# A change to a kernel

A Trainium2 kernel in Tile for eight cores. Each change is traced through the code before it is run; then its result is given, and at the end why.

## The inputs

From the reference program:

~~~python
kernel_name = 'mk_xattn_ffn_d2_seqx_r4_dc2b4e'
~~~

The reference program's inputs, by name, type and shape, before any split over the cores:

~~~text
x: bfloat16 [8, 256, 256]
ctx_1024: bfloat16 [8, 256, 256]
L0_xattn_Wq: bfloat16 [256, 256]
L0_xattn_bq: bfloat16 [256]
L0_xattn_Wk: bfloat16 [256, 256]
L0_xattn_bk: bfloat16 [256]
L0_xattn_Wv: bfloat16 [256, 256]
L0_xattn_bv: bfloat16 [256]
L0_xattn_Wo: bfloat16 [256, 256]
L0_xattn_bo: bfloat16 [256]
L0_ffn_router_weight: bfloat16 [8, 256]
L0_ffn_w1: bfloat16 [8, 512, 256]
L0_ffn_w2: bfloat16 [8, 256, 256]
L1_xattn_Wq: bfloat16 [256, 256]
L1_xattn_bq: bfloat16 [256]
L1_xattn_Wk: bfloat16 [256, 256]
L1_xattn_bk: bfloat16 [256]
L1_xattn_Wv: bfloat16 [256, 256]
L1_xattn_bv: bfloat16 [256]
L1_ffn_router_w: bfloat16 [8, 256]
L1_ffn_actor_w1: bfloat16 [50, 256]
L1_ffn_actor_b1: bfloat16 [50]
L1_ffn_actor_w2: bfloat16 [6, 50]
L1_ffn_actor_b2: bfloat16 [6]
L1_ffn_gate_w: bfloat16 [8, 672, 256]
L1_ffn_up_w: bfloat16 [8, 672, 256]
L1_ffn_down_w: bfloat16 [8, 256, 672]
~~~

## The kernel

This version passes the check below.

~~~python
import concourse.bass as bass
from concourse import mybir
from concourse.masks import make_identity
BF = mybir.dt.bfloat16
H16 = mybir.dt.float16
F = mybir.dt.float32
A = mybir.ActivationFunctionType
AX = mybir.AxisListType
OP = mybir.AluOpType
EPS = 1e-5
RG = [list(range(8))]
def input_shard_spec():
    b = ("core_a", "core_b", "hbm")
    return {"x": (b, None, None), "ctx_1024": (b, None, None)}
def kernel(tc, ins, outs):
    nc = tc.nc
    from contextlib import ExitStack
    with ExitStack() as es:
        cst = es.enter_context(tc.sbuf_pool(name="cst", bufs=1))
        class Stream:
            pass
        S = []
        for t in range(2):
            st = Stream()
            st.t = t
            st.wk = es.enter_context(tc.sbuf_pool(name=f"wk{t}", bufs=1))
            st.wk4 = es.enter_context(tc.sbuf_pool(name=f"wq{t}", bufs=5))
            st.lg = es.enter_context(tc.psum_pool(name=f"plg{t}", bufs=1))
            S.append(st)
        U = [es.enter_context(tc.psum_pool(name=f"pun{i}", bufs=1)) for i in range(4)]
        tr = es.enter_context(tc.psum_pool(name="ptr", bufs=1))
        pfl = es.enter_context(tc.psum_pool(name="pfl", bufs=1))
        es.enter_context(tc.manual_schedule())
        busy = [None, None]
        used = [0, 0, 0, 0, 0]
        def bank(pool, name, dt=F):
            if isinstance(pool, int):
                own = [0, 1] if pool == 0 else [2, 3]
                if busy[1 - pool] is None:
                    own = [0, 1, 2, 3]
                i = min(own, key=lambda j: used[j])
                used[4] += 1
                used[i] = used[4]
                pool = U[i]
            return pool.tile([128, 512 if dt == F else 1024], dt, tag="b", name=name)
        def full(name):
            ap = ins[name]
            return ap[tuple(slice(None) for _ in ap.shape)]
        def fl2(ap):
            return ap.rearrange("p a b -> p (a b)")
        W = {}
        P0, P1 = "L0_xattn_", "L1_xattn_"
        def mkw(key, eng):
            W[key] = cst.tile([128, 3, 256], BF, name=key)
            eng.memset(W[key][:, 2, :], 0.0)
        def loadw(key, bias, eng, eng2):
            t = W[key]
            eng.dma_start(out=t[:, 0:2, :], in_=full(key).rearrange("(k p) n -> p k n", p=128))
            eng2.dma_start(out=t[0:1, 2, :], in_=full(bias).unsqueeze(0))
        zer = cst.tile([128, 128], H16, name="zer")
        nc.vector.memset(zer[:], 1.0)
        def fill(n, cols=128):
            flb = bank(pfl, "flb")
            for _ in range(n):
                nc.tensor.matmul(flb[:, 0:cols], zer[:], zer[:, 0:cols], start=True, stop=True, skip_group_check=True)
        ident = cst.tile([128, 128], H16, name="ident")
        make_identity(nc, ident[:])
        xb = cst.tile([128, 2, 256], BF, name="xb")
        ctxT = cst.tile([128, 2, 256], BF, name="ctxT")
        nc.sync.dma_start_transpose(out=ctxT[:], in_=full("ctx_1024").rearrange("o s h -> (o s) h"))
        nc.scalar.dma_start(out=xb[:], in_=full("x").rearrange("o (t p) h -> p (o t) h", p=128))
        for k in ("Wk", "Wq", "Wv", "Wo"):
            mkw(P0 + k, nc.gpsimd)
        loadw(P0 + "Wk", P0 + "bk", nc.scalar, nc.gpsimd)
        loadw(P0 + "Wq", P0 + "bq", nc.scalar, nc.gpsimd)
        loadw(P0 + "Wv", P0 + "bv", nc.sync, nc.gpsimd)
        loadw(P0 + "Wo", P0 + "bo", nc.sync, nc.gpsimd)
        ones = cst.tile([128, 256], BF, name="ones")
        mhalf = cst.tile([128, 1], F, name="mhalf")
        nc.vector.memset(mhalf[:], -0.5)
        QW, KW, KT, VA = {}, {}, {}, {}
        for l in range(2):
            KW[l] = cst.tile([128, 3, 16, 32], BF, name=f"WkP{l}")
            QW[l] = cst.tile([128, 3, 16, 32], BF, name=f"WqP{l}")
        nc.vector.memset(KW[0][:], 0.0)
        nc.vector.memset(QW[0][:], 0.0)
        nc.vector.memset(ones[:], 1.0)
        w1T, w2T, gT, uT, dT = [], [], [], [], []
        w1f = full("L0_ffn_w1").rearrange("e i h -> (e i) h")
        w2f = full("L0_ffn_w2").rearrange("e h i -> (e h) i")
        gf = full("L1_ffn_gate_w").rearrange("e i h -> (e i) h")
        uf = full("L1_ffn_up_w").rearrange("e i h -> (e i) h")
        df = full("L1_ffn_down_w").rearrange("e h i -> (e h) i")
        def ldT(lst, name, shape, src):
            t = cst.tile(shape, BF, name=f"{name}{len(lst)}")
            nc.sync.dma_start_transpose(out=t[:], in_=src)
            lst.append(t)
        for c in range(4):
            ldT(w1T, "w1T", [128, 2, 1024], w1f[c * 1024:(c + 1) * 1024, :])
            if c % 2 == 0:
                ldT(w2T, "w2T", [128, 2, 1024], w2f[c * 512:c * 512 + 1024, :])
        for c in range(4):
            ldT(gT, "gT", [128, 2, 1344], gf[c * 1344:(c + 1) * 1344, :])
            ldT(uT, "uT", [128, 2, 1344], uf[c * 1344:(c + 1) * 1344, :])
            ldT(dT, "dT", [128, 5, 512], df[c * 512:(c + 1) * 512, 0:640])
        def prep_pads(l, eng, nm):
            dst = (KW if nm == "k" else QW)[l]
            eng.tensor_copy(dst[:, :, :, 0:16], W[f"L{l}_xattn_W{nm}"][:].rearrange("p k (h d) -> p k h d", d=16))
            if l == 0:
                eng.memset(dst[0:1, 2, :, 16:17], 4.0 if nm == "k" else -3.0)
        def kv_k(l, pool, gp, dve=False):
            if gp == 0:
                KT[l] = cst.tile([128, 4, 256], H16, name=f"KT{l}")
            pt = bank(pool, "kps")
            for gi in range(2):
                g = gp * 2 + gi
                for k in range(3):
                    nc.tensor.matmul(pt[:, gi * 256:(gi + 1) * 256], fl2(KW[l][:, k, 4 * g:4 * g + 4, :]), ctxT[:, k, :] if k < 2 else ones[:], start=(k == 0), stop=(k == 2))
                if gi == 0:
                    yield
            o = fl2(KT[l][:, 2 * gp:2 * gp + 2, :])
            if dve:
                nc.vector.tensor_scalar(out=o, in0=pt[:], scalar1=0.25, scalar2=None, op0=OP.mult)
            else:
                nc.scalar.activation(o, pt[:], A.Copy, scale=0.25)
            yield
        def kv_v(l, pool):
            va = VA[l] = cst.tile([128, 2, 16, 17], H16, name=f"VA{l}")
            nc.gpsimd.memset(va[:, :, :, 16:17], 1.0)
            pt = bank(pool, "vps")
            for kb in range(2):
                for k in range(3):
                    nc.tensor.matmul(pt[:, kb * 256:(kb + 1) * 256], ctxT[:, k, kb * 128:(kb + 1) * 128] if k < 2 else ones[:, 0:128], W[f"L{l}_xattn_Wv"][:, k, :], start=(k == 0), stop=(k == 2))
                if kb == 0:
                    yield
            nc.vector.tensor_copy(va[:, :, :, 0:16], pt[:].rearrange("p (k h d) -> p k h d", k=2, d=16))
            yield
        def kv1():
            yield from kv_k(1, pfl, 0, True)
            yield from kv_k(1, pfl, 1, True)
            yield from kv_v(1, pfl)
        tab = ["exp"]
        tiny = cst.tile([128, 1], F, name="tiny")
        def table(name):
            if tab[0] != name:
                nc.scalar.activation(tiny[:], mhalf[:], A.Exp if name == "exp" else A.Silu)
                tab[0] = name
        def evac(o, i, dve):
            if dve:
                nc.vector.tensor_copy(o, i)
            else:
                nc.scalar.activation(o, i, A.Copy)
        def g_ln(s, src, tag, dve=False):
            wk = s.wk
            st = wk.tile([128, 6], F, name="st")
            mv = wk.tile([128, 2], F, name="mv")
            nc.vector.bn_stats(st[:], src)
            nc.vector.bn_aggr(mv[:], st[:])
            rstd = wk.tile([128, 1], F, name="rstd")
            nc.vector.tensor_scalar(out=mv[:, 1:2], in0=mv[:, 1:2], scalar1=EPS, scalar2=None, op0=OP.add)
            nc.gpsimd.tensor_tensor(out=rstd[:], in0=mv[:, 1:2], in1=mhalf[:], op=OP.pow)
            yield 1.4
            xn = wk.tile([128, 256], H16, name="xn")
            nc.vector.tensor_scalar(out=xn[:], in0=src, scalar1=mv[:, 0:1], scalar2=rstd[:], op0=OP.subtract, op1=OP.mult)
            yield 0.4
            pt = bank(tr, "xTps", H16)
            for k in range(2):
                nc.tensor.transpose(pt[:, k * 128:(k + 1) * 128], xn[:, k * 128:(k + 1) * 128], ident[:])
            s.hT = wk.tile([128, 2, 128], H16, name="hT" + tag)
            evac(fl2(s.hT[:]), pt[:, 0:256], dve)
            yield 0.7
        def g_q(l, s):
            qps = bank(tr, "qps")
            for g in range(4):
                for k in range(3):
                    nc.tensor.matmul(qps[:, g * 128:(g + 1) * 128], fl2(QW[l][:, k, 4 * g:4 * g + 4, :]), s.hT[:, k, :] if k < 2 else ones[:, 0:128], start=(k == 0), stop=(k == 2))
            s.q1 = s.wk.tile([128, 4, 128], H16, name="q1")
            nc.scalar.activation(fl2(s.q1[:]), qps[:], A.Copy)
            yield 1.4
        def g_attn(l, s, ahead, side=None):
            ops = s.ops = bank(s.lg, "ops")
            q1, sbs, Es = s.q1, {}, {}
            def scores(b):
                gp, j = b // 4, b % 4
                r = slice(32 * j, 32 * j + 32)
                sb = sbs[b] = bank(s.t, "st")
                for kb in range(2):
                    for gi in range(2):
                        g, c = 2 * gp + gi, (kb * 2 + gi) * 128
                        nc.tensor.matmul(sb[:, c:c + 128], KT[l][r, g, kb * 128:(kb + 1) * 128], q1[r, g, :], start=True, stop=True)
            for b in range(ahead):
                scores(b)
            yield 0.4
            for b in range(8):
                gp, j = b // 4, b % 4
                E = s.wk4.tile([128, 2, 2, 128], H16 if l == 0 else BF, name=f"E{l}")
                nc.scalar.activation(E[:].rearrange("p a b c -> p (a b c)"), sbs[b][:], A.Exp)
                if b + ahead < 8:
                    scores(b + ahead)
                elif side is None and busy[1 - s.t] is None:
                    fill(4)
                if side is not None:
                    next(side, None)
                for gi in range(2):
                    h = 8 * gp + 4 * gi + j
                    for kb in range(2):
                        nc.tensor.matmul(ops[:, h * 17:h * 17 + 17], E[:, kb, gi, :], VA[l][:, kb, h, :], start=(b == 0 and gi == 0 and kb == 0), stop=(kb == 1), skip_group_check=True)
                yield 0.5
        def g_norm(l, s, src, dve=False):
            wk = s.wk
            ov = s.ops[:, 0:272].rearrange("p (h d) -> p h d", d=17)
            rc = wk.tile([128, 16], F, name="rc")
            nc.vector.reciprocal(rc[:], ov[:, :, 16])
            rcb = rc[:].unsqueeze(2).to_broadcast([128, 16, 16])
            xo = wk.tile([128, 256], F, name=f"xo{l}")
            cx = wk.tile([128, 256], H16 if l == 0 else F, name=f"cx{l}")
            nc.vector.tensor_tensor(out=cx[:].rearrange("p (h d) -> p h d", d=16), in0=ov[:, :, 0:16], in1=rcb, op=OP.mult)
            if l == 0:
                yield 0.8
                pt = bank(tr, "cTps", H16)
                for k in range(2):
                    nc.tensor.transpose(pt[:, k * 128:(k + 1) * 128], cx[:, k * 128:(k + 1) * 128], ident[:])
                cT = wk.tile([128, 2, 128], H16, name="cT")
                evac(fl2(cT[:]), pt[:, 0:256], dve)
                yield 0.8
                po = bank(tr, "wops")
                for k in range(3):
                    nc.tensor.matmul(po[:, 0:256], cT[:, k, :] if k < 2 else ones[:, 0:128], W["L0_xattn_Wo"][:, k, :], start=(k == 0), stop=(k == 2))
                nc.vector.tensor_tensor(out=xo[:], in0=po[:, 0:256], in1=src, op=OP.add)
                yield 0.8
            else:
                nc.vector.tensor_tensor(out=xo[:], in0=cx[:], in1=src, op=OP.add)
                yield 0.8
            s.x = xo[:]
        rT, aT, dL = [], {}, []
        tri = cst.tile([128, 8, 8], F, name="tri")
        rwn = cst.tile([8, 2, 256], BF, name="rwn")
        aw1n = cst.tile([50, 256], BF, name="aw1n")
        aw2n = cst.tile([6, 50], BF, name="aw2n")
        dn = cst.tile([128, 2, 8, 32], BF, name="dn")
        identb = cst.tile([128, 128], BF, name="identb")
        b1z = cst.tile([128, 56], BF, name="b1z")
        def loads2():
            g = nc.gpsimd
            g.dma_start(out=rwn[:, 0, :], in_=full("L0_ffn_router_weight"))
            g.dma_start(out=rwn[:, 1, :], in_=full("L1_ffn_router_w"))
            g.dma_start(out=aw1n[:], in_=full("L1_ffn_actor_w1"))
            g.dma_start(out=aw2n[:], in_=full("L1_ffn_actor_w2"))
            for k in "kvq":
                mkw(P1 + "W" + k, g)
                loadw(P1 + "W" + k, P1 + "b" + k, g, g)
            g.memset(tri[:], 0.0)
            for e in range(1, 8):
                g.memset(tri[:, e, 0:e], 1.0)
            g.memset(KW[1][:], 0.0)
            prep_pads(1, g, "k")
            g.memset(QW[1][:], 0.0)
            g.memset(b1z[:], 0.0)
        def loads3():
            g = nc.gpsimd
            prep_pads(1, g, "q")
            for b in range(2):
                g.dma_start(out=dn[:, b], in_=df[:, 640:672].rearrange("(e b p) i -> b p e i", b=2, p=128)[b])
            g.dma_start(out=b1z[0:1, 0:50], in_=full("L1_ffn_actor_b1").unsqueeze(0))
            g.dma_start(out=b1z[0:1, 50:56], in_=full("L1_ffn_actor_b2").unsqueeze(0))
        def prep_router():
            pt = bank(tr, "rwps", BF)
            for l in range(2):
                for k in range(2):
                    nc.tensor.transpose(pt[:, (2 * l + k) * 8:(2 * l + k) * 8 + 8], rwn[:, l, k * 128:(k + 1) * 128], identb[0:8, 0:8])
            for k in range(2):
                nc.tensor.transpose(pt[:, 64 + 64 * k:64 + 64 * k + 50], aw1n[:, k * 128:(k + 1) * 128], identb[0:50, 0:50])
            nc.tensor.transpose(pt[0:50, 256:262], aw2n[:], identb[0:6, 0:6])
            r = cst.tile([128, 4, 8], BF, name="rT")
            nc.vector.tensor_copy(fl2(r[:]), pt[:, 0:32])
            rT.append(r)
            a1 = cst.tile([128, 2, 50], BF, name="a1T")
            nc.vector.tensor_copy(a1[:], pt[:, 64:192].rearrange("p (k a) -> p k a", k=2)[:, :, 0:50])
            a2 = cst.tile([50, 6], BF, name="a2T")
            nc.vector.tensor_scalar(out=a2[:], in0=pt[0:50, 256:262], scalar1=0.5, scalar2=None, op0=OP.mult)
            aT["1"], aT["2"] = a1, a2
        def prep_dl():
            pt = bank(tr, "dlps", BF)
            for gq in range(2):
                for b in range(2):
                    nc.tensor.transpose(pt[:, (gq * 2 + b) * 128:(gq * 2 + b) * 128 + 128], fl2(dn[:, b, 4 * gq:4 * gq + 4, :]), identb[:])
            d = cst.tile([128, 2, 256], BF, name="dL")
            nc.vector.tensor_copy(fl2(d[:]), pt[:, 0:512])
            dL.append(d)
        def g_router(l, s):
            wk, hT = s.wk, s.hT
            lp = bank(tr, "lps")
            for k in range(2):
                nc.tensor.matmul(lp[:, 0:8], hT[:, k, :], rT[0][:, 2 * l + k, :], start=(k == 0), stop=(k == 1))
            lg = wk.tile([128, 8], F, name="lg")
            nc.vector.tensor_copy(lg[:], lp[:, 0:8])
            yield 0
            if l == 1:
                ap = bank(tr, "aps")
                for k in range(2):
                    nc.tensor.matmul(ap[0:50, 0:128], aT["1"][:, k, :], hT[:, k, :], start=(k == 0), stop=False)
                nc.tensor.matmul(ap[0:50, 0:128], b1z[:, 0:50], ones[:, 0:128], start=False, stop=True)
                ax = wk.tile([50, 128], F, name="ax")
                nc.vector.tensor_copy(ax[:], ap[0:50, 0:128])
                a2 = wk.tile([50, 128], F, name="a2")
                nc.gpsimd.tensor_tensor(out=a2[:], in0=ax[:], in1=ax[:], op=OP.mult)
                nc.gpsimd.tensor_scalar(out=a2[:], in0=a2[:], scalar1=0.044715, scalar2=1.0, op0=OP.mult, op1=OP.add)
                nc.gpsimd.tensor_tensor(out=a2[:], in0=a2[:], in1=ax[:], op=OP.mult)
                yield 0
            m8 = wk.tile([128, 1], F, name="m8")
            nc.vector.tensor_reduce(out=m8[:], in_=lg[:], axis=AX.X, op=OP.max)
            gt = wk.tile([128, 8, 8], F, name="gt")
            eq = wk.tile([128, 8, 8], F, name="eq")
            lj = lg[:].unsqueeze(1).to_broadcast([128, 8, 8])
            le = lg[:].unsqueeze(2).to_broadcast([128, 8, 8])
            nc.vector.tensor_tensor(out=gt[:], in0=lj, in1=le, op=OP.is_gt)
            nc.vector.tensor_tensor(out=eq[:], in0=lj, in1=le, op=OP.is_equal)
            nc.gpsimd.tensor_tensor(out=eq[:], in0=eq[:], in1=tri[:], op=OP.mult)
            nc.gpsimd.tensor_tensor(out=gt[:], in0=gt[:], in1=eq[:], op=OP.add)
            ld = wk.tile([128, 8], F, name="ld")
            nc.vector.tensor_scalar(out=ld[:], in0=lg[:], scalar1=m8[:], scalar2=None, op0=OP.subtract)
            th = wk.tile([128, 8], F, name="th")
            nc.scalar.activation(th[:], ld[:], A.Tanh, scale=0.5)
            yield 0
            if l == 1:
                nc.scalar.activation(a2[:], a2[:], A.Tanh, scale=0.7978845608028654)
                ag = wk.tile([50, 128], H16, name="ag")
                nc.vector.scalar_tensor_tensor(out=ag[:], in0=a2[:], scalar=1.0, in1=ax[:], op0=OP.add, op1=OP.mult)
            ex = wk.tile([128, 8], F, name="ex")
            dd = wk.tile([128, 8], F, name="dd")
            nc.vector.tensor_scalar(out=dd[:], in0=th[:], scalar1=-1.0, scalar2=1.0, op0=OP.mult, op1=OP.add)
            nc.vector.reciprocal(dd[:], dd[:])
            nc.vector.scalar_tensor_tensor(out=ex[:], in0=th[:], scalar=1.0, in1=dd[:], op0=OP.add, op1=OP.mult)
            rk = wk.tile([128, 8], F, name="rk")
            nc.vector.tensor_reduce(out=rk[:], in_=gt[:], axis=AX.X, op=OP.add)
            yield 0
            cb = wk.tile([128, 8], F, name="cb")
            sm = wk.tile([128, 1], F, name="sm")
            rsm = wk.tile([128, 1], F, name="rsm")
            sc = wk.tile([128, 8], F, name="sc")
            if l == 0:
                nc.vector.scalar_tensor_tensor(out=cb[:], in0=rk[:], scalar=1.5, in1=ex[:], op0=OP.is_lt, op1=OP.mult)
                nc.vector.tensor_reduce(out=sm[:], in_=cb[:], axis=AX.X, op=OP.add)
            else:
                nc.vector.tensor_reduce(out=sm[:], in_=ex[:], axis=AX.X, op=OP.add)
                ap = bank(tr, "alps")
                nc.tensor.matmul(ap[:, 0:6], ag[:], aT["2"][:], start=True, stop=False)
                nc.tensor.matmul(ap[:, 0:6], ones[:, 0:128], b1z[:, 50:56], start=False, stop=True)
                al = wk.tile([128, 8], F, name="al")
                nc.gpsimd.memset(al[:], -1e30)
                nc.vector.tensor_scalar(out=al[:, 0:6], in0=ap[:, 0:6], scalar1=-30.0, scalar2=30.0, op0=OP.max, op1=OP.min)
                mx = wk.tile([128, 8], F, name="mx")
                mi = wk.tile([128, 8], mybir.dt.uint32, name="mi")
                nc.vector.max(mx[:], al[:])
                nc.vector.max_index(mi[:], mx[:], al[:])
                kf = wk.tile([128, 1], F, name="kf")
                nc.vector.tensor_copy(kf[:], mi[:, 0:1])
                nc.vector.scalar_tensor_tensor(out=cb[:], in0=rk[:], scalar=kf[:], in1=ex[:], op0=OP.is_le, op1=OP.mult)
            nc.vector.reciprocal(rsm[:], sm[:])
            nc.vector.tensor_scalar(out=sc[:], in0=cb[:], scalar1=rsm[:], scalar2=None, op0=OP.mult)
            s.sc = sc
            if l == 1:
                yield 0
                scr = wk.tile([128, 8, 32], H16, name="scr")
                nc.gpsimd.tensor_copy(scr[:], sc[:].unsqueeze(2).to_broadcast([128, 8, 32]))
                yield 0
                bp = bank(tr, "bp")
                for gq in range(2):
                    nc.tensor.matmul(bp[:, gq * 128:gq * 128 + 128], fl2(scr[:, 4 * gq:4 * gq + 4, :]), ident[:], start=True, stop=True)
                s.sbc = wk.tile([128, 256], H16, name="sbc")
                nc.scalar.activation(s.sbc[:], bp[:, 0:256], A.Copy)
        def mgu(l, e, b):
            if l == 0:
                c = (e % 2) * 512 + b * 128
                w = w1T[e // 2]
                return [w[:, k, c:c + 128] for k in range(2)], [w[:, k, c + 256:c + 384] for k in range(2)], w2T[e // 4][:, b, (e % 4) * 256:(e % 4) * 256 + 256]
            c, ei = e // 2, e % 2
            o = ei * 672 + b * 128
            return [gT[c][:, k, o:o + 128] for k in range(2)], [uT[c][:, k, o:o + 128] for k in range(2)], dT[c][:, b, ei * 256:ei * 256 + 256]
        def act(s_, ps, tanh):
            a = s_.wk4.tile([128, 256], H16, name="a")
            s = s_.wk4.tile([128, 256], H16, name="s")
            if not tanh:
                nc.scalar.activation(s[:], ps[:, 0:256], A.Silu)
                nc.vector.tensor_tensor(out=a[:], in0=s[:], in1=ps[:, 256:512], op=OP.mult)
            else:
                nc.scalar.activation(s[:], ps[:, 0:256], A.Tanh, scale=0.5)
                p = s_.wk4.tile([128, 256], H16, name="p")
                nc.vector.scalar_tensor_tensor(out=p[:], in0=s[:], scalar=1.0, in1=ps[:, 0:256], op0=OP.add, op1=OP.mult)
                nc.vector.scalar_tensor_tensor(out=a[:], in0=p[:], scalar=0.5, in1=ps[:, 256:512], op0=OP.mult, op1=OP.mult)
            return a
        def g_units(l, s, dst):
            hT, src = s.hT, s.x
            rg = g_router(l, s)
            next(rg)
            nbk = 2 if l == 0 else 5
            lag = 3
            blocks = [(e, b) for e in range(8) for b in range(nbk)]
            nu = len(blocks) // 2
            acc = s.wk.tile([128, 256], F, name="acc")
            As, wss = {}, {}
            y = [None]
            def down(u):
                for ii in range(2):
                    e, b = blocks[2 * u + ii]
                    if b == 0:
                        y[0] = bank(s.lg, "y")
                    nc.tensor.matmul(y[0][:, 0:256], As[u][:, ii * 128:ii * 128 + 128], wss[u][ii][2], start=(b == 0), stop=(b == nbk - 1))
                    if b == nbk - 1:
                        last = l == 0 and e == 7
                        nc.vector.scalar_tensor_tensor(out=dst if last else acc[:], in0=y[0][:, 0:256], scalar=s.sc[:, e:e + 1], in1=src if e == 0 else acc[:], op0=OP.mult, op1=OP.add)
            for u in range(nu):
                ps = bank(s.t, "gu")
                ws = wss[u] = [mgu(l, *blocks[2 * u + ii]) for ii in range(2)]
                for wi in range(2):
                    for ii in range(2):
                        c = wi * 256 + ii * 128
                        for k in range(2):
                            nc.tensor.matmul(ps[:, c:c + 128], ws[ii][wi][k], hT[:, k, :], start=(k == 0), stop=(k == 1))
                As[u] = act(s, ps, tab[0] == "exp")
                next(rg, None)
                if u >= lag:
                    down(u - lag)
                yield (0.85 if l == 0 else 0.7)
            for _ in rg:
                pass
            if l == 1:
                ps = bank(s.t, "gul")
                for gq in range(2):
                    for ei in range(4):
                        e = 4 * gq + ei
                        c, o = e // 2, (e % 2) * 672 + 640
                        r = slice(32 * ei, 32 * ei + 32)
                        for wi, w in enumerate((gT, uT)):
                            sl = slice(wi * 256 + gq * 128, wi * 256 + gq * 128 + 128)
                            for k in range(2):
                                nc.tensor.matmul(ps[r, sl], w[c][:, k, o:o + 32], hT[:, k, :], start=(k == 0), stop=(k == 1), tile_position=(0, 32 * ei), skip_group_check=True)
                a = act(s, ps, tab[0] == "exp")
                a2 = s.wk.tile([128, 256], H16, name="aL")
                nc.vector.tensor_tensor(out=a2[:], in0=a[:], in1=s.sbc[:], op=OP.mult)
            for u in range(nu - lag, nu):
                down(u)
            if l == 1:
                yy = bank(s.lg, "y")
                for gq in range(2):
                    nc.tensor.matmul(yy[:, 0:256], a2[:, gq * 128:gq * 128 + 128], dL[0][:, gq, :], start=(gq == 0), stop=(gq == 1))
                nc.vector.tensor_tensor(out=dst, in0=yy[:, 0:256], in1=acc[:], op=OP.add)
            else:
                s.x = dst
            yield 0.8
        mine = cst.tile([128, 2, 256], BF, name="mine")
        every = cst.tile([128, 8, 512], BF, name="every")
        def wide(s, g):
            busy[s.t] = "wide"
            yield from g
            busy[s.t] = None
        def chain(s, g):
            for d in g:
                if busy[1 - s.t] is None:
                    fill(NFC)
                yield d
        NFC = 4
        def g_stream(s):
            t = s.t
            x0 = xb[:, t, :]
            yield from wide(s, g_attn(0, s, 4, kv1() if t == 1 else None))
            if t == 1:
                table("silu")
            yield from chain(s, g_norm(0, s, x0, t == 0))
            yield from chain(s, g_ln(s, s.x, "m", t == 0))
            x2 = s.wk.tile([128, 256], F, name="x2")
            yield from wide(s, g_units(0, s, x2[:]))
            yield from chain(s, g_ln(s, s.x, "a"))
            if t == 0:
                table("exp")
            yield from chain(s, g_q(1, s))
            yield from wide(s, g_attn(1, s, 2))
            if t == 1:
                table("silu")
            yield from chain(s, g_norm(1, s, s.x))
            yield from chain(s, g_ln(s, s.x, "m"))
            yield from wide(s, g_units(1, s, mine[:, t, :]))
        A_, B_ = S
        fill(32)
        lnA, lnB = g_ln(A_, xb[:, 0, :], "a"), g_ln(B_, xb[:, 1, :], "a")
        prep_pads(0, nc.vector, "k")
        next(lnA)
        for _ in kv_k(0, U[0], 0):
            pass
        for _ in kv_k(0, U[1], 1):
            pass
        next(lnB)
        next(lnA)
        prep_pads(0, nc.vector, "q")
        next(lnA)
        next(lnB)
        for _ in g_q(0, A_):
            pass
        next(lnB)
        for _ in kv_v(0, pfl):
            pass
        for _ in g_q(0, B_):
            pass
        loads2()
        nc.vector.tensor_copy(identb[:], ident[:])
        ga, gb = g_stream(A_), g_stream(B_)
        clk = [0.0, 4.0]
        extra = [(1.5, prep_router), (9.0, loads3), (18.0, prep_dl)]
        gens = [ga, gb]
        while gens[0] or gens[1]:
            i = 0 if gens[0] and (not gens[1] or clk[0] <= clk[1]) else 1
            while extra and extra[0][0] <= clk[i]:
                extra.pop(0)[1]()
            try:
                clk[i] += next(gens[i])
            except StopIteration:
                gens[i] = None
        mf = mine[:].rearrange("p t h -> p (t h)")
        with tc.collective(replica_groups=RG, shared_outs=[every[:]], sems=1) as cc:
            (recv,) = cc.sems
            inc = cc.remote_dma_broadcast_einops(every[:], mf, remote_sem=recv, repeat="R p f -> S p R f")
            cc.wait_inc(recv, inc, acquire=[every[:]])
        o = outs[0][:, :, :].rearrange("r (t p) h -> p r t h", p=128)
        ev = every[:].rearrange("p r (t h) -> p r t h", t=2)
        for t in range(2):
            (nc.sync if t == 0 else nc.scalar).dma_start(out=o[:, :, t, :], in_=ev[:, :, t, :])
~~~

## The check

Each version is built for the chip and then run in the instruction-level simulator with its race detector on. The run must end, and the outputs must be finite and agree with the reference within bounds. A version can fail by a data race, a semaphore race, a deadlock, NaN or inf, wrong values, a read of memory that it has not written, or a refusal by the build. The simulator fills memory that was never written with NaN and refuses most reads of bytes that still belong to an earlier tile. Tile gives a tile its slot at its first write; tiles of one tag take their slots in the order in which the code first writes them, while other ready work may be reordered; a deadlock over slots is found when the kernel is built.

## Change 1, to the kernel above

~~~diff
--- before.py
+++ after.py
@@ -24,7 +24,7 @@
             st = Stream()
             st.t = t
             st.wk = es.enter_context(tc.sbuf_pool(name=f"wk{t}", bufs=1))
-            st.wk4 = es.enter_context(tc.sbuf_pool(name=f"wq{t}", bufs=5))
+            st.wk4 = es.enter_context(tc.sbuf_pool(name=f"wq{t}", bufs=6))
             st.lg = es.enter_context(tc.psum_pool(name=f"plg{t}", bufs=1))
             S.append(st)
         U = [es.enter_context(tc.psum_pool(name=f"pun{i}", bufs=1)) for i in range(4)]
@@ -33,10 +33,10 @@
         es.enter_context(tc.manual_schedule())
         busy = [None, None]
         used = [0, 0, 0, 0, 0]
-        def bank(pool, name, dt=F):
+        def bank(pool, name, dt=F, own2=False):
             if isinstance(pool, int):
                 own = [0, 1] if pool == 0 else [2, 3]
-                if busy[1 - pool] is None:
+                if busy[1 - pool] is None and not own2:
                     own = [0, 1, 2, 3]
                 i = min(own, key=lambda j: used[j])
                 used[4] += 1
@@ -59,8 +59,8 @@
             eng2.dma_start(out=t[0:1, 2, :], in_=full(bias).unsqueeze(0))
         zer = cst.tile([128, 128], H16, name="zer")
         nc.vector.memset(zer[:], 1.0)
+        flb = bank(pfl, "flb")
         def fill(n, cols=128):
-            flb = bank(pfl, "flb")
             for _ in range(n):
                 nc.tensor.matmul(flb[:, 0:cols], zer[:], zer[:, 0:cols], start=True, stop=True, skip_group_check=True)
         ident = cst.tile([128, 128], H16, name="ident")
@@ -136,9 +136,9 @@
             nc.vector.tensor_copy(va[:, :, :, 0:16], pt[:].rearrange("p (k h d) -> p k h d", k=2, d=16))
             yield
         def kv1():
-            yield from kv_k(1, pfl, 0, True)
-            yield from kv_k(1, pfl, 1, True)
-            yield from kv_v(1, pfl)
+            yield from kv_k(1, 1, 0, True)
+            yield from kv_k(1, 1, 1, True)
+            yield from kv_v(1, 1)
         tab = ["exp"]
         tiny = cst.tile([128, 1], F, name="tiny")
         def table(name):
@@ -155,11 +155,12 @@
             st = wk.tile([128, 6], F, name="st")
             mv = wk.tile([128, 2], F, name="mv")
             nc.vector.bn_stats(st[:], src)
+            yield 0.45
             nc.vector.bn_aggr(mv[:], st[:])
             rstd = wk.tile([128, 1], F, name="rstd")
             nc.vector.tensor_scalar(out=mv[:, 1:2], in0=mv[:, 1:2], scalar1=EPS, scalar2=None, op0=OP.add)
             nc.gpsimd.tensor_tensor(out=rstd[:], in0=mv[:, 1:2], in1=mhalf[:], op=OP.pow)
-            yield 1.4
+            yield 0.95
             xn = wk.tile([128, 256], H16, name="xn")
             nc.vector.tensor_scalar(out=xn[:], in0=src, scalar1=mv[:, 0:1], scalar2=rstd[:], op0=OP.subtract, op1=OP.mult)
             yield 0.4
@@ -183,7 +184,7 @@
             def scores(b):
                 gp, j = b // 4, b % 4
                 r = slice(32 * j, 32 * j + 32)
-                sb = sbs[b] = bank(s.t, "st")
+                sb = sbs[b] = bank(s.t, "st", own2=(l == 1))
                 for kb in range(2):
                     for gi in range(2):
                         g, c = 2 * gp + gi, (kb * 2 + gi) * 128
@@ -211,12 +212,13 @@
             ov = s.ops[:, 0:272].rearrange("p (h d) -> p h d", d=17)
             rc = wk.tile([128, 16], F, name="rc")
             nc.vector.reciprocal(rc[:], ov[:, :, 16])
+            yield 0.3
             rcb = rc[:].unsqueeze(2).to_broadcast([128, 16, 16])
             xo = wk.tile([128, 256], F, name=f"xo{l}")
             cx = wk.tile([128, 256], H16 if l == 0 else F, name=f"cx{l}")
             nc.vector.tensor_tensor(out=cx[:].rearrange("p (h d) -> p h d", d=16), in0=ov[:, :, 0:16], in1=rcb, op=OP.mult)
             if l == 0:
-                yield 0.8
+                yield 0.5
                 pt = bank(tr, "cTps", H16)
                 for k in range(2):
                     nc.tensor.transpose(pt[:, k * 128:(k + 1) * 128], cx[:, k * 128:(k + 1) * 128], ident[:])
@@ -294,81 +296,92 @@
                 nc.tensor.matmul(lp[:, 0:8], hT[:, k, :], rT[0][:, 2 * l + k, :], start=(k == 0), stop=(k == 1))
             lg = wk.tile([128, 8], F, name="lg")
             nc.vector.tensor_copy(lg[:], lp[:, 0:8])
-            yield 0
+            yield
             if l == 1:
                 ap = bank(tr, "aps")
                 for k in range(2):
                     nc.tensor.matmul(ap[0:50, 0:128], aT["1"][:, k, :], hT[:, k, :], start=(k == 0), stop=False)
                 nc.tensor.matmul(ap[0:50, 0:128], b1z[:, 0:50], ones[:, 0:128], start=False, stop=True)
+            m8 = wk.tile([128, 1], F, name="m8")
+            nc.vector.tensor_reduce(out=m8[:], in_=lg[:], axis=AX.X, op=OP.max)
+            gt = wk.tile([128, 8, 8], F, name="gt")
+            eq = wk.tile([128, 8, 8], F, name="eq")
+            lj = lg[:].unsqueeze(1).to_broadcast([128, 8, 8])
+            le = lg[:].unsqueeze(2).to_broadcast([128, 8, 8])
+            nc.vector.tensor_tensor(out=eq[:], in0=lj, in1=le, op=OP.is_equal)
+            nc.vector.tensor_tensor(out=gt[:], in0=lj, in1=le, op=OP.is_gt)
+            nc.gpsimd.tensor_tensor(out=eq[:], in0=eq[:], in1=tri[:], op=OP.mult)
+            nc.gpsimd.tensor_tensor(out=gt[:], in0=gt[:], in1=eq[:], op=OP.add)
+            ld = wk.tile([128, 8], F, name="ld")
+            nc.vector.tensor_scalar(out=ld[:], in0=lg[:], scalar1=m8[:], scalar2=None, op0=OP.subtract)
+            yield
+            th = wk.tile([128, 8], F, name="th")
+            nc.scalar.activation(th[:], ld[:], A.Tanh, scale=0.5)
+            if l == 1:
                 ax = wk.tile([50, 128], F, name="ax")
                 nc.vector.tensor_copy(ax[:], ap[0:50, 0:128])
                 a2 = wk.tile([50, 128], F, name="a2")
                 nc.gpsimd.tensor_tensor(out=a2[:], in0=ax[:], in1=ax[:], op=OP.mult)
                 nc.gpsimd.tensor_scalar(out=a2[:], in0=a2[:], scalar1=0.044715, scalar2=1.0, op0=OP.mult, op1=OP.add)
                 nc.gpsimd.tensor_tensor(out=a2[:], in0=a2[:], in1=ax[:], op=OP.mult)
-                yield 0
-            m8 = wk.tile([128, 1], F, name="m8")
-            nc.vector.tensor_reduce(out=m8[:], in_=lg[:], axis=AX.X, op=OP.max)
-            gt = wk.tile([128, 8, 8], F, name="gt")
-            eq = wk.tile([128, 8, 8], F, name="eq")
-            lj = lg[:].unsqueeze(1).to_broadcast([128, 8, 8])
-            le = lg[:].unsqueeze(2).to_broadcast([128, 8, 8])
-            nc.vector.tensor_tensor(out=gt[:], in0=lj, in1=le, op=OP.is_gt)
-            nc.vector.tensor_tensor(out=eq[:], in0=lj, in1=le, op=OP.is_equal)
-            nc.gpsimd.tensor_tensor(out=eq[:], in0=eq[:], in1=tri[:], op=OP.mult)
-            nc.gpsimd.tensor_tensor(out=gt[:], in0=gt[:], in1=eq[:], op=OP.add)
-            ld = wk.tile([128, 8], F, name="ld")
-            nc.vector.tensor_scalar(out=ld[:], in0=lg[:], scalar1=m8[:], scalar2=None, op0=OP.subtract)
-            th = wk.tile([128, 8], F, name="th")
-            nc.scalar.activation(th[:], ld[:], A.Tanh, scale=0.5)
-            yield 0
-            if l == 1:
-                nc.scalar.activation(a2[:], a2[:], A.Tanh, scale=0.7978845608028654)
-                ag = wk.tile([50, 128], H16, name="ag")
-                nc.vector.scalar_tensor_tensor(out=ag[:], in0=a2[:], scalar=1.0, in1=ax[:], op0=OP.add, op1=OP.mult)
+            yield
+            dd = wk.tile([128, 8], F, name="dd")
+            rk = wk.tile([128, 8], F, name="rk")
+            nc.vector.tensor_scalar(out=dd[:], in0=th[:], scalar1=-1.0, scalar2=1.0, op0=OP.mult, op1=OP.add)
+            nc.vector.tensor_reduce(out=rk[:], in_=gt[:], axis=AX.X, op=OP.add)
+            nc.vector.reciprocal(dd[:], dd[:])
+            yield
             ex = wk.tile([128, 8], F, name="ex")
-            dd = wk.tile([128, 8], F, name="dd")
-            nc.vector.tensor_scalar(out=dd[:], in0=th[:], scalar1=-1.0, scalar2=1.0, op0=OP.mult, op1=OP.add)
-            nc.vector.reciprocal(dd[:], dd[:])
             nc.vector.scalar_tensor_tensor(out=ex[:], in0=th[:], scalar=1.0, in1=dd[:], op0=OP.add, op1=OP.mult)
-            rk = wk.tile([128, 8], F, name="rk")
-            nc.vector.tensor_reduce(out=rk[:], in_=gt[:], axis=AX.X, op=OP.add)
-            yield 0
             cb = wk.tile([128, 8], F, name="cb")
             sm = wk.tile([128, 1], F, name="sm")
             rsm = wk.tile([128, 1], F, name="rsm")
             sc = wk.tile([128, 8], F, name="sc")
             if l == 0:
+                yield
                 nc.vector.scalar_tensor_tensor(out=cb[:], in0=rk[:], scalar=1.5, in1=ex[:], op0=OP.is_lt, op1=OP.mult)
+                yield
                 nc.vector.tensor_reduce(out=sm[:], in_=cb[:], axis=AX.X, op=OP.add)
-            else:
-                nc.vector.tensor_reduce(out=sm[:], in_=ex[:], axis=AX.X, op=OP.add)
-                ap = bank(tr, "alps")
-                nc.tensor.matmul(ap[:, 0:6], ag[:], aT["2"][:], start=True, stop=False)
-                nc.tensor.matmul(ap[:, 0:6], ones[:, 0:128], b1z[:, 50:56], start=False, stop=True)
-                al = wk.tile([128, 8], F, name="al")
-                nc.gpsimd.memset(al[:], -1e30)
-                nc.vector.tensor_scalar(out=al[:, 0:6], in0=ap[:, 0:6], scalar1=-30.0, scalar2=30.0, op0=OP.max, op1=OP.min)
-                mx = wk.tile([128, 8], F, name="mx")
-                mi = wk.tile([128, 8], mybir.dt.uint32, name="mi")
-                nc.vector.max(mx[:], al[:])
-                nc.vector.max_index(mi[:], mx[:], al[:])
-                kf = wk.tile([128, 1], F, name="kf")
-                nc.vector.tensor_copy(kf[:], mi[:, 0:1])
-                nc.vector.scalar_tensor_tensor(out=cb[:], in0=rk[:], scalar=kf[:], in1=ex[:], op0=OP.is_le, op1=OP.mult)
+                nc.vector.reciprocal(rsm[:], sm[:])
+                nc.vector.tensor_scalar(out=sc[:], in0=cb[:], scalar1=rsm[:], scalar2=None, op0=OP.mult)
+                s.sc = sc
+                return
+            nc.scalar.activation(a2[:], a2[:], A.Tanh, scale=0.7978845608028654)
+            yield
+            nc.vector.tensor_reduce(out=sm[:], in_=ex[:], axis=AX.X, op=OP.add)
+            ag = wk.tile([50, 128], H16, name="ag")
+            nc.vector.scalar_tensor_tensor(out=ag[:], in0=a2[:], scalar=1.0, in1=ax[:], op0=OP.add, op1=OP.mult)
+            al = wk.tile([128, 8], F, name="al")
+            nc.gpsimd.memset(al[:], -1e30)
             nc.vector.reciprocal(rsm[:], sm[:])
+            yield
+            ap = bank(tr, "alps")
+            nc.tensor.matmul(ap[:, 0:6], ag[:], aT["2"][:], start=True, stop=False)
+            nc.tensor.matmul(ap[:, 0:6], ones[:, 0:128], b1z[:, 50:56], start=False, stop=True)
+            yield
+            nc.vector.tensor_scalar(out=al[:, 0:6], in0=ap[:, 0:6], scalar1=-30.0, scalar2=30.0, op0=OP.max, op1=OP.min)
+            yield
+            mx = wk.tile([128, 8], F, name="mx")
+            mi = wk.tile([128, 8], mybir.dt.uint32, name="mi")
+            nc.vector.max(mx[:], al[:])
+            nc.vector.max_index(mi[:], mx[:], al[:])
+            yield
+            kf = wk.tile([128, 1], F, name="kf")
+            nc.vector.tensor_copy(kf[:], mi[:, 0:1])
+            nc.vector.scalar_tensor_tensor(out=cb[:], in0=rk[:], scalar=kf[:], in1=ex[:], op0=OP.is_le, op1=OP.mult)
             nc.vector.tensor_scalar(out=sc[:], in0=cb[:], scalar1=rsm[:], scalar2=None, op0=OP.mult)
             s.sc = sc
-            if l == 1:
-                yield 0
-                scr = wk.tile([128, 8, 32], H16, name="scr")
-                nc.gpsimd.tensor_copy(scr[:], sc[:].unsqueeze(2).to_broadcast([128, 8, 32]))
-                yield 0
-                bp = bank(tr, "bp")
-                for gq in range(2):
-                    nc.tensor.matmul(bp[:, gq * 128:gq * 128 + 128], fl2(scr[:, 4 * gq:4 * gq + 4, :]), ident[:], start=True, stop=True)
-                s.sbc = wk.tile([128, 256], H16, name="sbc")
-                nc.scalar.activation(s.sbc[:], bp[:, 0:256], A.Copy)
+            yield
+            scr = wk.tile([128, 8, 32], H16, name="scr")
+            nc.gpsimd.tensor_copy(scr[:], sc[:].unsqueeze(2).to_broadcast([128, 8, 32]))
+            yield
+            yield
+            bp = bank(tr, "bp")
+            for gq in range(2):
+                nc.tensor.matmul(bp[:, gq * 128:gq * 128 + 128], fl2(scr[:, 4 * gq:4 * gq + 4, :]), ident[:], start=True, stop=True)
+            yield
+            s.sbc = wk.tile([128, 256], H16, name="sbc")
+            nc.scalar.activation(s.sbc[:], bp[:, 0:256], A.Copy)
         def mgu(l, e, b):
             if l == 0:
                 c = (e % 2) * 512 + b * 128
@@ -394,7 +407,8 @@
             rg = g_router(l, s)
             next(rg)
             nbk = 2 if l == 0 else 5
-            lag = 3
+            lag = 3 if l == 0 else 4
+            s.sc = None
             blocks = [(e, b) for e in range(8) for b in range(nbk)]
             nu = len(blocks) // 2
             acc = s.wk.tile([128, 256], F, name="acc")
@@ -408,6 +422,8 @@
                     nc.tensor.matmul(y[0][:, 0:256], As[u][:, ii * 128:ii * 128 + 128], wss[u][ii][2], start=(b == 0), stop=(b == nbk - 1))
                     if b == nbk - 1:
                         last = l == 0 and e == 7
+                        while s.sc is None:
+                            next(rg)
                         nc.vector.scalar_tensor_tensor(out=dst if last else acc[:], in0=y[0][:, 0:256], scalar=s.sc[:, e:e + 1], in1=src if e == 0 else acc[:], op0=OP.mult, op1=OP.add)
             for u in range(nu):
                 ps = bank(s.t, "gu")
@@ -421,7 +437,9 @@
                 next(rg, None)
                 if u >= lag:
                     down(u - lag)
-                yield (0.85 if l == 0 else 0.7)
+                yield (0.8 if l == 0 else 0.7)
+                if s.sc is None:
+                    next(rg, None)
             for _ in rg:
                 pass
             if l == 1:
@@ -460,61 +478,78 @@
                     fill(NFC)
                 yield d
         NFC = 4
-        def g_stream(s):
-            t = s.t
-            x0 = xb[:, t, :]
-            yield from wide(s, g_attn(0, s, 4, kv1() if t == 1 else None))
-            if t == 1:
-                table("silu")
-            yield from chain(s, g_norm(0, s, x0, t == 0))
-            yield from chain(s, g_ln(s, s.x, "m", t == 0))
-            x2 = s.wk.tile([128, 256], F, name="x2")
-            yield from wide(s, g_units(0, s, x2[:]))
-            yield from chain(s, g_ln(s, s.x, "a"))
-            if t == 0:
-                table("exp")
-            yield from chain(s, g_q(1, s))
-            yield from wide(s, g_attn(1, s, 2))
-            if t == 1:
-                table("silu")
-            yield from chain(s, g_norm(1, s, s.x))
-            yield from chain(s, g_ln(s, s.x, "m"))
-            yield from wide(s, g_units(1, s, mine[:, t, :]))
+        def seg(*gens):
+            clk = [0.0] * len(gens)
+            live = [True] * len(gens)
+            while live[0]:
+                i = min((i for i in range(len(gens)) if live[i]), key=lambda i: clk[i])
+                try:
+                    clk[i] += next(gens[i])
+                except StopIteration:
+                    live[i] = False
+        def cat(*gens):
+            for g in gens:
+                yield from g() if callable(g) else g
+        def do(f):
+            def g():
+                f()
+                return
+                yield
+            return g
         A_, B_ = S
-        fill(32)
+        fill(36)
         lnA, lnB = g_ln(A_, xb[:, 0, :], "a"), g_ln(B_, xb[:, 1, :], "a")
+        next(lnA)
+        next(lnB)
+        next(lnA)
+        next(lnB)
         prep_pads(0, nc.vector, "k")
         next(lnA)
         for _ in kv_k(0, U[0], 0):
             pass
-        for _ in kv_k(0, U[1], 1):
-            pass
-        next(lnB)
-        next(lnA)
         prep_pads(0, nc.vector, "q")
         next(lnA)
+        for _ in kv_k(0, U[1], 1):
+            pass
+        for _ in g_q(0, A_):
+            pass
         next(lnB)
-        for _ in g_q(0, A_):
-            pass
         next(lnB)
-        for _ in kv_v(0, pfl):
+        for _ in kv_v(0, U[2]):
             pass
         for _ in g_q(0, B_):
             pass
         loads2()
         nc.vector.tensor_copy(identb[:], ident[:])
-        ga, gb = g_stream(A_), g_stream(B_)
-        clk = [0.0, 4.0]
-        extra = [(1.5, prep_router), (9.0, loads3), (18.0, prep_dl)]
-        gens = [ga, gb]
-        while gens[0] or gens[1]:
-            i = 0 if gens[0] and (not gens[1] or clk[0] <= clk[1]) else 1
-            while extra and extra[0][0] <= clk[i]:
-                extra.pop(0)[1]()
-            try:
-                clk[i] += next(gens[i])
-            except StopIteration:
-                gens[i] = None
+        x2 = [s.wk.tile([128, 256], F, name="x2") for s in S]
+        g = wide(A_, g_attn(0, A_, 3))
+        for i, d in enumerate(g):
+            if i == 4:
+                prep_router()
+        ca = cat(lambda: chain(A_, g_norm(0, A_, xb[:, 0, :], True)), lambda: chain(A_, g_ln(A_, A_.x, "m", True)))
+        cb_ = wide(B_, g_attn(0, B_, 3, kv1()))
+        seg(cb_, ca)
+        table("silu")
+        loads3()
+        cb_ = cat(lambda: chain(B_, g_norm(0, B_, xb[:, 1, :])), lambda: chain(B_, g_ln(B_, B_.x, "m")))
+        seg(ca, cb_)
+        ua = wide(A_, g_units(0, A_, x2[0][:]))
+        seg(ua, cb_)
+        for _ in cb_:
+            pass
+        ca = cat(lambda: chain(A_, g_ln(A_, A_.x, "a")), do(lambda: table("exp")), lambda: chain(A_, g_q(1, A_)), lambda: wide(A_, g_attn(1, A_, 2)),
+                 lambda: chain(A_, g_norm(1, A_, A_.x)), do(prep_dl), lambda: chain(A_, g_ln(A_, A_.x, "m")))
+        ub = wide(B_, g_units(0, B_, x2[1][:]))
+        seg(ub, ca)
+        cb_ = cat(lambda: chain(B_, g_ln(B_, B_.x, "a")), lambda: chain(B_, g_q(1, B_)), lambda: wide(B_, g_attn(1, B_, 2)),
+                  do(lambda: table("silu")), lambda: chain(B_, g_norm(1, B_, B_.x)), lambda: chain(B_, g_ln(B_, B_.x, "m")))
+        seg(ca, cb_)
+        ua = wide(A_, g_units(1, A_, mine[:, 0, :]))
+        seg(cb_, ua)
+        ub = wide(B_, g_units(1, B_, mine[:, 1, :]))
+        seg(ub, ua)
+        for _ in ua:
+            pass
         mf = mine[:].rearrange("p t h -> p (t h)")
         with tc.collective(replica_groups=RG, shared_outs=[every[:]], sems=1) as cc:
             (recv,) = cc.sems
~~~

### Trace

1. The diff in order.
 - Pool `wq{t}` goes from 5 to 6 slots (tags E0, E1, a, s, p).
 - `bank` gains `own2`, which keeps a stream on its two U banks.
 - `flb` becomes one tile, allocated once in `pfl`.
 - `kv1` moves from `pfl` to int pool 1 (U banks).
 - `g_ln` and `g_norm` gain yields.
 - Layer-1 scores pass `own2`.
 - `g_router` is reordered with more yields. Tiles `aps`, `alps` and `bp` in `tr` now live across a yield.
 - `g_units`: `lag` is 4 for l=1, `s.sc` starts as None, and extra `next(rg)` calls appear.
 - The clocked driver becomes `seg`/`cat`/`do`. The prologue is reordered and `kv_v(0)` uses `U[2]`.

2. Space. Six slots add E0 1024 + E1 1024 + a, s, p 3×512 = 3584 bytes per stream, 7168 in all. The large constants are w1T 16384, w2T 8192, gT and uT 21504 each, dT 20480, KW/QW 12288, W 10752 and `every` 8192. These come to about 117 KiB, and the rest is tens of KiB at most. The usable limit on the SBUF page of the Trainium skill is about 208 KiB, so the total should fit. PSUM stays at 2+4+1+1 = 8 banks.

3. `flb` never dies between fills: does anyone else need `pfl`? Its former users were `kv1` and `kv_v(0, pfl)`. They now name pool 1 and `U[2]`, so `flb` is the only tile of that slot. Only TensorE writes it, and nothing reads it.

4. Prologue. `g_ln` now has four steps.
 - The calls are A1, B1, A2, B2, `prep_pads k`, A3, `kv_k`, `prep_pads q`, A4, `kv_k`, `g_q(A)`, B3, B4, `kv_v`, `g_q(B)`.
 - A4 sets `A_.hT` before `g_q(A)`, and B4 sets `B_.hT` before `g_q(B)`.
 - QW is filled before either. `mhalf` is memset earlier.
 - `rstd` is produced in step 2 and read in step 3.

5. `kv1` on U banks during B's layer-0 attention, `ahead`=3. A's `wide` was exhausted, so `busy[0]` is None and four banks w, x, y, z rotate by least use.
 - scores 0, 1, 2 take w, x, y.
 - b=0: exp0, scores3 to z, kps to w (exp0 already issued).
 - b=1: exp1, scores4 to x, kps second half and DVE evacuation.
 - b=2: exp2, scores5 to y, second kps to z, which still holds scores3.
 Does that deadlock? The kps matmul waits for exp3, which is emitted later, but on ScalarE. exp3 needs only scores3, already ahead on TensorE, and the fourth of six E slots. A's interleaved chain evacuates with `dve=True`, so no ScalarE work sits between. The wait has an end.

6. The rest of that loop.
 - b=3: scores6 takes w (kps evacuated), then kps2 is finished and evacuated.
 - b=4: scores7 takes x, and vps takes y, held by scores5 until exp5, the sixth E slot. The reasoning of step 5 applies.
 - b=5: vps ends. The side generator has six yields, all used by b=5.
 The earlier version already contains such a forward wait: B starts at clock 4.0 while A stands at 4.4 with `busy[0]="wide"`, so four scores went onto banks 2 and 3 before any exp was issued. The builder therefore accepts the shape.

7. Do the inputs of `kv1` exist? `loads2()` issues L1 Wk, Wv, their biases, the memsets and `prep_pads(1, g, "k")` before B's attention. `prep_pads(1, "q")` is in `loads3()`, before either `g_q(1)`. `prep_router()` follows the `identb` copy. `prep_dl` follows `loads3`, which loads `dn`.

8. `g_router` order, l=1, counting `next` calls: #1 lp; u0 #2 aps and ranks; #3 after the yield copies ax; u1 #4 dd; #5 ex and the a2 Tanh; u2 #6 ag and al memset; #7 alps; u3 #8 clamp; #9 max; u4 #10 sets sc; u5 #11 scr; u6 #12 empty; u7 #13 bp; u8 #14 sbc. Every value is written before it is read. `ap` is rebound only after ax is copied. sc exists before `down(0)` at u=4.

9. `tr` has one slot. `aps` is held over the outer yield from u0 to u1, and `bp` from u7 to u8. If the other stream put a transpose and its DVE evacuation there, the ax copy behind it on the in-order VectorE could close a cycle. So the clocks matter.
 - `seg(ub, ca)`: ub lasts 7.2. ca runs ln 2.5, q 1.4, attention .4, then b=0..5, clock 7.3; b=6, 7 remain.
 - `seg(ca, cb_)`: ca lasts 1.0+1.1+2.5 = 4.6. cb_ reaches 4.3 for b=0 and stands at 4.8.
 - `seg(cb_, ua)`: cb_ does b=1..7 at 0..3.0, norm at 3.5 and 3.8, ln at 4.6, 5.05, 6.0, 6.4.
 ua runs u0 at 0, u1 at .7, u7 at 4.9, u8 at 5.6. Between 0 and .7 only b=2 runs, with no `tr`. Between 4.9 and 5.6 only the 5.05 step runs, `bn_aggr` and rstd. The xTps at 6.4 comes after sbc.

10. B's turn, `seg(ub, ua)`: ua stands at u=11 with its router finished, and units do not otherwise touch `tr`. B's `aps` and `bp` therefore meet no competitor. For l=0 the router has only `lp`, which is copied before the yield. `alps` is written at #7 and read at #8 inside one outer step.

11. l=0 timing: sc is set at #7, after u2's yield, and `down(0)` runs at u=3. The generator's `return` there is absorbed by `next(rg, None)`. With lag 4, live `a` tiles number five at u≥4, within six slots. The final `gul` adds one to four.

12. Layer-1 scores with `own2`: b uses two banks, exp(b) precedes scores(b+2) into the same bank. While a stream is wide, the other's gu tiles keep to the other pair. Outside that they are consumed in their own step, so later scores wait only on earlier work.

13. Driver. `seg` ends only when its first generator is exhausted, so `wide` clears `busy`. Lambdas evaluate `A_.x` and `B_.x` late, after `s.x` is set. The leftover `cb_` and `ua` are drained before `mine` is sent. `tab` picks Silu or Tanh at trace time, and both forms compute the same function.

14. Forecast: the riskiest access is the `aps`/`bp` hold in the single `tr` slot. The clock values of step 9 keep other `tr` users outside it. The forward bank waits of step 5 end because exp3 and exp5 depend on nothing behind them. No fault was found, so a pass is expected.

Verdict before the run: it passes the check (chance of passing: 85 in 100).

### Result

The version passed the check.

## Why change 1 passed

A near version deadlocked:

~~~text
concourse.bass_interp.DeadlockException: Deadlock detected!
Tile gu_1274 (needed by I-1275, InstMatmult from kernel.py::435) is waiting for a slot of tag 'b' of pool 'pun0' (bufs=1); all of that tag's slots are held by st_1248.
If the tiles on a line above must be live at the same time, raise bufs= for their tag or give some of them another tag.
Core 0, ins I-1276, InstMatmult from kernel.py::435 deadlocked waiting for instruction I-1275, InstMatmult from kernel.py::435 to start in instruction I-1276
Core 0, ins I-1277, InstMatmult from kernel.py::435 deadlocked waiting for instruction I-1276, InstMatmult from kernel.py::435 to start in instruction I-1277
[cut]
~~~

From that version to this one:

~~~diff
--- before.py
+++ after.py
@@ -34,8 +34,8 @@
         busy = [None, None]
         used = [0, 0, 0, 0, 0]
-        def bank(pool, name, dt=F):
+        def bank(pool, name, dt=F, own2=False):
             if isinstance(pool, int):
                 own = [0, 1] if pool == 0 else [2, 3]
-                if busy[1 - pool] is None:
+                if busy[1 - pool] is None and not own2:
                     own = [0, 1, 2, 3]
                 i = min(own, key=lambda j: used[j])
@@ -185,5 +185,5 @@
                 gp, j = b // 4, b % 4
                 r = slice(32 * j, 32 * j + 32)
-                sb = sbs[b] = bank(s.t, "st")
+                sb = sbs[b] = bank(s.t, "st", own2=(l == 1))
                 for kb in range(2):
                     for gi in range(2):
~~~

The place most easily broken is the hand-over from `seg(ca, cb_)` to `seg(cb_, ua)`. B's layer-1 attention begins at clock 3.9 while A is in its layer-norm, so `busy[0]` is None. Without `own2`, `bank` would offer B's score tiles all four U banks. At the switch B has issued exp 0, then runs b=1 (exp 1, scores 3). Scores 2 and 3 stay unread. A's `g_units(1, ...)` then sets `busy[0]="wide"`, sees B wide, and confines its gu tiles to `own = [0, 1]`.

That fits the near version's message: `gu_1274` waits for `pun0`, held by `st_1248`. The part of the message shown does not print the rest of the ring. Likely, u0's activation in `act` precedes B's next Exp on ScalarE. The Exp would free the bank, the activation waits for gu, and gu waits for the bank. The Trainium skill gives ScalarE a strict FIFO queue, and the code runs under `manual_schedule`.

`sb = sbs[b] = bank(s.t, "st", own2=(l == 1))` keeps B on banks 2 and 3 whatever `busy[0]` says, so A's gu tiles in 0 and 1 never meet an unread score. The deciding rule, one slot per U pool, is in the code and the message. Other forward waits, such as the second kps on the bank of scores 3, end because exp 3 stands behind nothing that waits on them.

On a chip. No chip run of this version is shown, and a pass in the simulator leaves that open.

The trace in hindsight. The forecast was right. Step 12 came nearest: it named `own2` and the separate pairs, but for the times when a stream is not wide it followed only the gu tiles. It did not follow score tiles issued before A turned wide and still unread afterwards, which is the case the near version failed on. Step 14 then ranked the `aps`/`bp` hold as riskiest instead. Step 9 already had the clocks needed: B's b=0 ends at 4.8, then `ua` starts. Recounted, the router calls, clocks, bank rotation and byte sums agree with the code. The pass settles, at the build, the forward bank waits of step 5 and the single `tr` slot of step 9.

To carry over. When a bank picker depends on whether the other stream is busy, check the tiles picked before that state flips: if they are still unread, see whether their reader is queued behind work of the stream that now claims the bank.
